# A change to a kernel

A Trainium2 kernel in Tile. Each change is traced through the code before it is run; then its result is given, and at the end why.

## The inputs

The reference program's inputs, by name, type and shape:

~~~text
L0_attn_x: float32 [1, 1024, 512]
L0_attn_Wq: float32 [4096, 512]
L0_attn_Wk: float32 [1024, 512]
L0_attn_Wv: float32 [1024, 512]
L0_attn_Wo: float32 [512, 4096]
L0_attn_q_norm_w: float32 [128]
L0_attn_k_norm_w: float32 [128]
L0_ffn_gate_w: int32 [512, 1792]
L0_ffn_gate_z: int32 [4, 1792]
L0_ffn_gate_s: float32 [4, 1792]
L0_ffn_up_w: int32 [512, 1792]
L0_ffn_up_z: int32 [4, 1792]
L0_ffn_up_s: float32 [4, 1792]
L0_ffn_down_w: int32 [1792, 512]
L0_ffn_down_z: int32 [14, 512]
L0_ffn_down_s: float32 [14, 512]
~~~

## The kernel

This version passes the check below.

~~~python
import math
from contextlib import ExitStack
import numpy as np
import concourse.bass as bass
import concourse.tile as tile
from concourse import mybir
from concourse.masks import make_identity
from concourse._compat import with_exitstack
F32 = mybir.dt.float32
F32R = mybir.dt.float32r
F16 = mybir.dt.float16
BF16 = mybir.dt.bfloat16
I32 = mybir.dt.int32
AF = mybir.ActivationFunctionType
ALU = mybir.AluOpType
AX = mybir.AxisListType
PSUM = bass.MemoryType.PSUM
DRAM = bass.MemoryType.DRAM
P = 128
S = 1024
DM = 512
H = 32
HKV = 8
NH = 4
HD = 128
FF = 1792
NI = FF // P
NT = S // P
HT = NT // 2
KT = DM // P
WARM = 40
QB = 256
NQT = QB // P
MAGIC = 0x5F3759DF
Q_SCALE = 2.0**11
P_SCALE = 2.0**14
V_SCALE = 2.0**14
FIRST_ORDER = (3, 2, 1, 0)
ORDER = (2, 3, 0, 1)
LAST_ORDER = (2, 3, 1, 0)
AV_LAG = 9
FINISH_BLOCK = 3
KEYS_BLOCK = 2
VALUES_BLOCK = 3
WO_SPLIT = 6
WO_LOAD = 10
GATE_LOADS = [25, 26, 28, 30]
GATE_SUMS = [27, 28, 30, 31]
GATE_STEP = 2
PF_BUFS = 5
P16_BUFS = 4
_START = 2 ** (-(2 ** (-(math.log2(H) - 3))))
SLOPES = np.array([_START * _START**i for i in range(H)], dtype=np.float32)
@with_exitstack
def attention_gated_by_ffn_kernel(ctx, tc, x, gu_w, gu_z, gu_s, dn_w, dn_z, dn_s, wq, wkv, wo, qnw, knw, out):
    nc = tc.nc
    ve, se, ge, te, sp = nc.vector, nc.scalar, nc.gpsimd, nc.tensor, nc.sync
    const = ctx.enter_context(tc.tile_pool(name="const", bufs=1))
    dram = ctx.enter_context(tc.tile_pool(name="scratch", bufs=1, space=DRAM))
    psum = ctx.enter_context(tc.tile_pool(name="psum", bufs=2, space=PSUM))
    def ps2(name):
        return psum.tile([P, 2, 512], F32, tag="s", name=name)
    def ps1(tag, name):
        return psum.tile([P, 512], F32, tag=tag, name=name)
    def rsqrt_seed(v, y):
        ve.tensor_scalar(y.bitcast(I32), v.bitcast(I32), 1, None, ALU.logical_shift_right)
        ve.tensor_scalar(y.bitcast(I32), y.bitcast(I32), -1, MAGIC, ALU.mult, ALU.add)
    def rsqrt(pool, v, y, name, meanwhile):
        t = pool.tile([P, v.shape[1]], F32, name=f"{name}_t")
        se.activation(y, v, AF.Sqrt)
        meanwhile()
        ve.reciprocal(y, y)
        ve.scalar_tensor_tensor(t, v, -0.5, y, ALU.mult, ALU.mult)
        ve.tensor_tensor(t, t, y, ALU.mult)
        ve.scalar_tensor_tensor(y, t, 1.5, y, ALU.add, ALU.mult)
    def split_r(src, hi, lo, meanwhile=lambda: None):
        se.copy(hi, src)
        meanwhile()
        ve.tensor_tensor(lo, src, hi.bitcast(F32), ALU.subtract)
    def mm3(ps, lhs, rhs, first, last):
        (lh, ll), (rh, rl) = lhs, rhs
        te.matmul(ps, lhsT=lh, rhs=rh, start=first, stop=False)
        te.matmul(ps, lhsT=lh, rhs=rl, start=False, stop=False)
        te.matmul(ps, lhsT=ll, rhs=rh, start=False, stop=last)
    ident = const.tile([P, P], F32, name="ident")
    make_identity(nc, ident)
    ones_bf = const.tile([P, P], BF16, name="ones_bf")
    ve.memset(ones_bf, 1.0)
    rv = const.tile([P, HKV], F32, name="rv")
    wn = const.tile([P, HD], F32, name="wn")
    cs = const.tile([P, 1], F32, name="cs")
    rc = const.tile([P, 1], F32, name="rc")
    kd = [dram.tile([NT, P, 2 * HD], F16, name=f"kd{g}") for g in range(HKV)]
    vd = [dram.tile([P, NT, 2 * HD], F16, name=f"vd{g}") for g in range(HKV)]
    qd = [dram.tile([NT, P, 2 * NH * HD], F16, name=f"qd{g}") for g in range(HKV)]
    ald = [dram.tile([1, 2 * HD], F32, name=f"ald{i}") for i in range(HKV // 2)]
    gd = dram.tile([NT, P, DM], F32, name="gd")
    left = ExitStack()
    xp = left.enter_context(tc.tile_pool(name="xnT", bufs=1))
    xth = xp.tile([P, KT, S], F32R, name="xth")
    xtl = xp.tile([P, KT, S], F32R, name="xtl")
    wp = left.enter_context(tc.tile_pool(name="w", bufs=1))
    wide = ctx.enter_context(tc.tile_pool(name="wide", bufs=2, side="right"))
    ffn = ExitStack()
    fp = ffn.enter_context(tc.tile_pool(name="ffn", bufs=1, side="right"))
    h = fp.tile([P, NI, S], F32, name="h")
    gp = ffn.enter_context(tc.tile_pool(name="gu", bufs=2, side="right"))
    gu_raw, gu_hl = {}, {}
    def gu_load(it):
        wi = gp.tile([P, KT, 256], I32, tag="wi", name=f"gui{it}")
        if it:
            sp.dma_start(wi, gu_w[it])
        else:
            sp.dma_start(wi[:, :, :P], gu_w[it][:, :, :P])
        zi = gp.tile([P, 256], I32, tag="zi", name=f"guz{it}")
        si = gp.tile([P, 256], F32, tag="si", name=f"gus{it}")
        sp.dma_start(zi, gu_z[:, it].unsqueeze(1).to_broadcast([KT, P // KT, 256]))
        sp.dma_start(si, gu_s[:, it].unsqueeze(1).to_broadcast([KT, P // KT, 256]))
        if not it:
            sp.dma_start(wi[:, :, P:], gu_w[it][:, :, P:])
        gu_raw[it] = (wi, zi, si)
    def gate_or_up(half):
        return slice(0, 256) if half is None else slice(half * P, half * P + P)
    def gu_subtract(it, half=None):
        if len(gu_raw[it]) == 3:
            gu_raw[it] += (gp.tile([P, KT, 256], F32, tag="wf", name=f"guf{it}"),)
        wi, zi, si, wf = gu_raw[it]
        c = gate_or_up(half)
        ve.tensor_tensor(wf[:, :, c], wi[:, :, c], zi[:, c].unsqueeze(1).to_broadcast(list(wf[:, :, c].shape)), ALU.subtract)
    def gu_scale(it, half=None):
        wi, zi, si, wf = gu_raw[it]
        c = gate_or_up(half)
        ge.tensor_tensor(wf[:, :, c], wf[:, :, c], si[:, c].unsqueeze(1).to_broadcast(list(wf[:, :, c].shape)), ALU.mult)
    def gu_dequant(it):
        gu_subtract(it)
        gu_scale(it)
    def gu_split(it, half=None, meanwhile=lambda: None):
        if it not in gu_hl:
            wh = gp.tile([P, KT, 256], F32R, tag="wh", name=f"guh{it}")
            wl = gp.tile([P, KT, 256], F32R, tag="wl", name=f"gul{it}")
            gu_hl[it] = (wh, wl)
        c = gate_or_up(half)
        wh, wl = gu_hl[it]
        split_r(gu_raw[it][3][:, :, c], wh[:, :, c], wl[:, :, c], meanwhile)
    def gu_products(it, tb, step=512):
        wh, wl = gu_hl[it]
        ps = ps2(f"gu_ps{it}_{tb}")
        for m in range(2):
            ws = slice(m * P, m * P + P)
            for c0 in range(0, 512, step):
                cols = slice(tb * 512 + c0, tb * 512 + c0 + step)
                early = step < 512 and tb + c0 == 0
                passes = ((wh, xth), (wh, xtl), (wl, xth)) if early else ((wh, xth), (wl, xth), (wh, xtl))
                for k, (w, xt) in enumerate(passes):
                    for j in range(KT):
                        te.matmul(
                            ps[:, m, c0 : c0 + step],
                            lhsT=w[:, j, ws],
                            rhs=xt[:, j, cols],
                            start=k + j == 0,
                            stop=k == 2 and j == KT - 1,
                        )
        return ps
    def gu_act(it, tb, ps):
        sg = gp.tile([P, 512], F32, tag="sg", name=f"sg{it}_{tb}")
        se.activation(sg, ps[:, 0, :], AF.Silu)
        ve.tensor_tensor(h[:, it, tb * 512 : tb * 512 + 512], sg, ps[:, 1, :], ALU.mult)
    mv = [const.tile([P, HT, 2], F32, name=f"mv{i}") for i in range(2)]
    rstd, xs, xn, xt_ps, st = {}, {}, {}, {}, {}
    def ln_load(t):
        if t < HT:
            xs[t] = gp.tile([P, DM], F32, tag="dsi" if t % 2 else "dzi", name=f"xs{t}")
        else:
            k = t - HT
            xs[t] = h[:, NI - 2 + k // 2, (k % 2) * DM : (k % 2 + 1) * DM]
        sp.dma_start(xs[t], x[t * P : (t + 1) * P, :])
    def ln_stats(t):
        st[t] = const.tile([P, 6], F32, tag="st", name=f"st{t}", bufs=3)
        ve.bn_stats(st[t], xs[t])
    def ln_moments(t):
        ve.bn_aggr(mv[t // HT][:, t % HT, :], st.pop(t))
    def ln_rstd(half, meanwhile=lambda: None):
        var = const.tile([P, HT], F32, name=f"var{half}")
        ve.tensor_scalar(var, mv[half][:, :, 1], 1e-5, None, ALU.add)
        rstd[half] = const.tile([P, HT], F32, name=f"rstd{half}")
        rsqrt(const, var, rstd[half], f"ln{half}", meanwhile)
    def ln_norm(t):
        half, r = divmod(t, HT)
        xn[t] = gp.tile([P, DM], F32, tag="hl" if t % 2 else "hh", name=f"xn{t}", bufs=3)
        ve.tensor_scalar(xn[t], xs[t], mv[half][:, r, 0:1], rstd[half][:, r : r + 1], ALU.subtract, ALU.mult)
    def ln_transpose(t):
        xt_ps[t] = ps1("o" if t % 2 else "m", f"xt_ps{t}").rearrange("p (j c) -> p j c", j=KT)
        src = xn[t].rearrange("p (c j) -> p j c", j=KT)
        for j in range(KT):
            te.transpose(xt_ps[t][:, j, :], src[:, j, :], ident)
    def ln_split(t):
        cols = slice(t * P, (t + 1) * P)
        split_r(xt_ps[t], xth[:, :, cols], xtl[:, :, cols])
    for t in range(HT):
        ln_load(t)
    gu_load(0)
    gu_load(1)
    for t in range(HT, NT):
        ln_load(t)
    warm = ps1("m", "warm")
    for i in range(WARM):
        te.transpose(warm[:, :P], ident, ident)
    for t in range(HT):
        ln_stats(t)
        if t:
            ln_moments(t - 1)
    ln_moments(HT - 1)
    ln_rstd(0, lambda: gu_subtract(0, 0))
    gu_scale(0, 0)
    for t in range(HT):
        ln_norm(t)
        ln_transpose(t)
    gu_subtract(0, 1)
    gu_scale(0, 1)
    gu_split(0, 0, lambda: (ln_split(0), ln_split(1)))
    ln_split(2)
    ln_split(3)
    gu_subtract(1, 0)
    gu_scale(1, 0)
    gu_split(0, 1)
    ps = gu_products(0, 0, 256)
    gu_subtract(1, 1)
    gu_scale(1, 1)
    gu_split(1, 0)
    for t in range(HT, NT):
        ln_stats(t)
        if t > HT:
            ln_moments(t - 1)
        if t == HT + 1:
            gu_split(1, 1)
    ln_moments(NT - 1)
    ln_rstd(1)
    for t in range(HT, NT):
        ln_norm(t)
    gu_act(0, 0, ps)
    ps = gu_products(1, 0)
    for t in range(HT, NT):
        ln_transpose(t)
        ln_split(t)
    gu_act(1, 0, ps)
    gu_load(2)
    gu_dequant(2)
    gu_act(0, 1, gu_products(0, 1, 256))
    gu_split(2)
    gu_act(1, 1, gu_products(1, 1))
    dn_raw, dn_w_hl, dn_h_hl = {}, {}, {}
    def dn_load(it):
        if it % 2 == 0:
            wi = gp.tile([P, 2, DM], I32, tag="wi", name=f"dni{it}")
            sp.dma_start(wi, dn_w[it * P : (it + 2) * P, :].rearrange("(t p) c -> p t c", p=P))
            wf = gp.tile([P, 2, DM], F32, tag="wf", name=f"dnf{it}")
            wh = gp.tile([P, 2, DM], F32R, tag="wh", name=f"dnh{it}")
            wl = gp.tile([P, 2, DM], F32R, tag="wl", name=f"dnl{it}")
            dn_raw["pair"] = (wi, wf, wh, wl)
        zi = gp.tile([P, DM], I32, tag="dzi", name=f"dnz{it}")
        si = gp.tile([P, DM], F32, tag="dsi", name=f"dns{it}")
        sp.dma_start(zi, dn_z[it].partition_broadcast(P))
        sp.dma_start(si, dn_s[it].partition_broadcast(P))
        dn_raw[it] = tuple(w[:, it % 2, :] for w in dn_raw["pair"]) + (zi, si)
    def dn_dequant(it):
        wi, wf, wh, wl, zi, si = dn_raw[it]
        ve.tensor_tensor(wf, wi, zi, ALU.subtract)
        ge.tensor_tensor(wf, wf, si, ALU.mult)
    def dn_split_w(it):
        wi, wf, wh, wl, zi, si = dn_raw.pop(it)
        split_r(wf, wh, wl)
        dn_w_hl[it] = (wh, wl)
    def dn_split_h(it, tb):
        hh = gp.tile([P, 512], F32R, tag="hh", name=f"hh{it}_{tb}", bufs=3)
        hl = gp.tile([P, 512], F32R, tag="hl", name=f"hl{it}_{tb}", bufs=3)
        split_r(h[:, it, tb * 512 : tb * 512 + 512], hh, hl)
        dn_h_hl[it, tb] = (hh, hl)
    qwb = wp.tile([P, HD], F32, name="qwb")
    kwb = wp.tile([P, HD], F32, name="kwb")
    wm = wp.tile([P, 1], F32, name="wm")
    def norm_weights():
        sp.dma_start(qwb, qnw.partition_broadcast(P))
        sp.dma_start(kwb, knw.partition_broadcast(P))
        ve.tensor_tensor(wn, qwb, kwb, ALU.mult)
        ve.tensor_reduce(wm, wn, AX.X, ALU.max, apply_absolute_value=True)
        ve.tensor_scalar(wm, wm, 1e-5, None, ALU.max)
        ve.tensor_scalar(cs, wm, 1.0 / (Q_SCALE * Q_SCALE * math.sqrt(HD)), None, ALU.mult)
        ve.reciprocal(rc, cs)
        ve.reciprocal(wm, wm)
        ve.tensor_scalar(wn, wn, wm, -Q_SCALE, ALU.mult, ALU.mult)
    clock, finishing = [0], {}
    def finish_step():
        for f in finishing.pop(clock[0], ()):
            f()
        clock[0] += 1
    def defer(steps, f):
        finishing.setdefault(clock[0] + steps, []).append(f)
    def spare(k, name):
        return ps2(name)[:, 0, :] if k else ps1("m", name)
    class Projection:
        def __init__(self, k, kind, i):
            self.k, self.kind, self.i, self.name = k, kind, i, f"{kind}{i}"
            self.n = NH if kind == "q" else 2
            self.f, self.ss, self.inv = {}, {}, {}
        def load(self, j):
            if j == 0:
                self.raw = wide.tile([P, KT, 512], F32, tag="wide", name=f"w{self.name}")
            sp.dma_start(self.raw[:, j], (wq if self.kind == "q" else wkv)[self.i, :, j])
        def squares(self):
            if self.kind == "kv":
                self.sq = wp.tile([P, KT, 256], BF16, tag="sq", name=f"sq{self.i}")
                se.activation(self.sq, self.raw[:, :, 256:512], AF.Square)
        def norms(self):
            if self.kind == "kv":
                pn = spare(self.k, f"n2_ps{self.i}")[:, :256]
                for j in range(KT):
                    te.matmul(pn, lhsT=ones_bf, rhs=self.sq[:, j, :], start=j == 0, stop=j == KT - 1)
                self.al = wp.tile([P, 256], F32, tag="al", name=f"al{self.i}")
                ve.tensor_scalar(self.al, pn, DM / V_SCALE**2, 1e-30, ALU.mult, ALU.max)
                rsqrt_seed(self.al, self.al)
        def scale(self):
            if self.kind == "kv":
                sp.dma_start(ald[self.i], self.al[0:1, :])
                wv = self.raw[:, :, 256:512]
                ve.tensor_tensor(wv, wv, self.al.unsqueeze(1).to_broadcast([P, KT, 256]), ALU.mult)
        def factors(self):
            if self.kind == "kv":
                self.ri = wp.tile([P, 2], F32, tag="ri", name=f"ri{self.i}")
                sp.dma_start(self.ri, ald[self.i].rearrange("o (i p) -> p (o i)", p=P))
        def undo(self):
            if self.kind == "kv":
                ve.reciprocal(self.ri, self.ri)
                ve.tensor_scalar(rv[:, 2 * self.i : 2 * self.i + 2], self.ri, 1.0 / P_SCALE, None, ALU.mult)
        def split(self, j):
            if j == 0:
                self.wh = wp.tile([P, KT, 512], F32R, tag="wh", name=f"wh_{self.name}", bufs=2)
                self.wl = wp.tile([P, KT, 512], F32R, tag="wl", name=f"wl_{self.name}", bufs=2)
            se.copy(self.wh[:, j], self.raw[:, j])
            ve.tensor_tensor(self.wl[:, j], self.raw[:, j], self.wh[:, j].bitcast(F32), ALU.subtract)
        def tile(self, t):
            n, half, r = self.n, t // HT, t % HT
            if r == 0:
                self.f[half] = fq.tile([P, HT, n, HD], F32, tag="f", name=f"f_{self.name}_{half}", bufs=3)
                self.ss[half] = fq.tile([P, HT, n], F32, tag="ss", name=f"ss_{self.name}_{half}", bufs=3)
                self.jk = wp.tile([P, NH, HD], BF16, tag="jk", name=f"jk_{self.name}_{half}")
            ps = ps1("o" if t % 2 else "m", f"ps_{self.name}_{t}")
            rows = slice(t * P, (t + 1) * P)
            for j in range(KT):
                mm3(ps, (xth[:, j, rows], xtl[:, j, rows]), (self.wh[:, j, :], self.wl[:, j, :]), j == 0, j == KT - 1)
            se.copy(self.f[half][:, r], ps[:, : n * HD].rearrange("p (g d) -> p g d", g=n))
            for i in range(n):
                se.activation(self.jk[:, i], ps[:, i * HD : (i + 1) * HD], AF.Square, accum_out=self.ss[half][:, r, i : i + 1])
            if self.kind == "kv":
                v16 = wp.tile([P, 2, 2, HD], F16, tag="v16", name=f"v16_{self.i}_{t}", bufs=3)
                vp = ps[:, 256:512].rearrange("p (g d) -> p g d", g=2)
                se.copy(v16[:, :, 0, :], vp)
                ve.tensor_tensor(v16[:, :, 1, :], vp, v16[:, :, 0, :], ALU.subtract)
                defer(1, lambda: self.store_values(t, v16))
        def store_values(self, t, v16):
            for i in range(2):
                sp.dma_start(vd[2 * self.i + i][:, t, :], v16[:, i].rearrange("p a d -> p (a d)"))
        def inverse(self, half):
            m = HT * self.n
            a = fq.tile([P, m], F32, tag="ms", name=f"ms_{self.name}_{half}")
            y = fq.tile([P, m], F32, tag="inv", name=f"inv_{self.name}_{half}")
            w = fq.tile([P, m], F32, tag="nwt", name=f"nwt_{self.name}_{half}")
            ve.tensor_scalar(a, self.ss[half].rearrange("p t g -> p (t g)"), 1.0 / HD, 1e-6, ALU.mult, ALU.add)
            rsqrt_seed(a, y)
            self.inv[half] = (y, a, w)
        def newton(self, half, last):
            y, a, w = self.inv[half]
            c = Q_SCALE if last and self.kind == "q" else 1.0
            ge.tensor_tensor(w, a, y, ALU.mult)
            ge.tensor_tensor(w, w, y, ALU.mult)
            ge.tensor_scalar(w, w, -0.5 * c, 1.5 * c, ALU.mult, ALU.add)
            ge.tensor_tensor(y, y, w, ALU.mult)
        def normalize(self, t):
            half, r, n = t // HT, t % HT, self.n
            f = self.f[half][:, r]
            ib = self.inv[half][0][:, n * r : n * r + n].unsqueeze(2).to_broadcast([P, n, HD])
            ge.tensor_tensor(f, f, ib, ALU.mult)
        def halves(self, t):
            f = self.f[t // HT][:, t % HT]
            n = self.n
            if self.kind == "q":
                a16 = fq.tile([P, 2, n, HD], F16, tag="a16", name=f"q16_{self.i}_{t}", bufs=5)
                hi, lo = a16[:, 0], a16[:, 1]
            else:
                a16 = fq.tile([P, 2, 2, HD], F16, tag="a16", name=f"k16_{self.i}_{t}", bufs=5)
                hi, lo = a16[:, :, 0, :], a16[:, :, 1, :]
                ve.tensor_tensor(f, f, wn.unsqueeze(1).to_broadcast([P, 2, HD]), ALU.mult)
            ve.tensor_copy(hi, f)
            ve.tensor_tensor(lo, f, hi, ALU.subtract)
            defer(2 if self.k == len(projections) - 1 else 1, lambda: self.transposed(t, a16))
        def transposed(self, t, a16):
            tr = fq.tile([P, 2 * self.n, P], F16, tag="tr", name=f"tr_{self.name}_{t}", bufs=5)
            sp.dma_start_transpose(tr, a16.rearrange("p a g d -> p (a g d)"))
            defer(4 if self.k == len(projections) - 1 else 2, lambda: self.store(t, tr))
        def store(self, t, tr):
            if self.kind == "q":
                sp.dma_start(qd[self.i][t], tr.rearrange("p c t -> p (c t)"))
            else:
                for i in range(2):
                    sp.dma_start(kd[2 * self.i + i][t], tr[:, 2 * i : 2 * i + 2].rearrange("p c t -> p (c t)"))
    projections = []
    for pr in range(HKV // 2):
        for kind, i in (("kv", pr), ("q", 2 * pr), ("q", 2 * pr + 1)):
            projections.append(Projection(len(projections), kind, i))
    def prepare(k, t):
        if k < len(projections):
            p = projections[k]
            if t == 0:
                p.squares()
            elif t == 1:
                p.norms()
            elif t == 3:
                p.scale()
            elif t == 5:
                p.factors()
            elif t == 7:
                p.undo()
            if p.kind == "q" and 2 <= t < 6:
                p.split(t - 2)
            elif p.kind == "kv" and 4 <= t < 6:
                p.split(2 * t - 8)
                p.split(2 * t - 7)
    for it in range(2, NI):
        if it < 2 + 2 * KT:
            projections[(it - 2) // KT].load((it - 2) % KT)
        elif it == 2 + 2 * KT:
            norm_weights()
        if NI - 5 <= it < NI - 1:
            prepare(0, it - NI + 5)
        if it + 1 < NI:
            gu_load(it + 1)
            gu_dequant(it + 1)
        else:
            dn_load(0)
            dn_load(1)
            dn_dequant(0)
        gu_act(it, 0, gu_products(it, 0))
        if it + 1 < NI:
            gu_split(it + 1)
        else:
            dn_split_w(0)
            dn_split_h(0, 0)
        gu_act(it, 1, gu_products(it, 1))
    acc = {}
    for it in range(NI):
        for tb in range(2):
            if it == 0 and tb == 0:
                acc[0] = [ps1("o" if i % 2 else "m", f"dn_ps0_{i}") for i in range(4)]
            elif it == 0:
                pair = [ps2(f"dn_ps1_{i}") for i in range(2)]
                acc[1] = [pair[i // 2][:, i % 2, :] for i in range(4)]
            if tb == 0:
                if it + 2 < NI:
                    dn_load(it + 2)
                dn_split_h(it, 1)
                if it + 1 < NI:
                    dn_dequant(it + 1)
            elif it + 1 < NI:
                dn_split_h(it + 1, 0)
                dn_split_w(it + 1)
            wh, wl = dn_w_hl[it]
            hh, hl = dn_h_hl.pop((it, tb))
            for i in range(4):
                c = slice(i * P, i * P + P)
                mm3(acc[tb][i], (hh[:, c], hl[:, c]), (wh, wl), it == 0, it == NI - 1)
            if it >= NI - 4 and tb:
                prepare(0, 8 - NI + it)
            if it == NI - 1:
                for i in range(4):
                    go = h[:, i, tb * 512 : tb * 512 + 512]
                    se.activation(go, acc[tb][i], AF.Silu)
                    sp.dma_start(gd[tb * 4 + i], go)
    ffn.close()
    fq = ctx.enter_context(tc.tile_pool(name="finish", bufs=2, side="right"))
    ap1 = ctx.enter_context(tc.tile_pool(name="attn1", bufs=2, side="right"))
    nrel = ap1.tile([P, S], F32, name="nrel", bufs=1)
    ge.iota(nrel, pattern=[[-1, S]], base=S - P, channel_multiplier=1, allow_small_or_imprecise_dtypes=True)
    ge.affine_select(nrel, nrel, pattern=[[-1, S]], compare_op=ALU.is_ge, fill=1e20, base=S - P, channel_multiplier=1)
    def queue_half(p, half):
        last = p is projections[-1]
        def due(steps, i, f):
            t = half * HT + i
            c = TILES - early + BS * (NB * (1 + t // 2) + FINISH_BLOCK) + 4 * (t % 2) if last else clock[0] + i
            finishing.setdefault(c + steps, []).append(f)
        due(0, 0, lambda: p.inverse(half))
        for i in range(3):
            due((i + 1) // 2, 0, lambda i=i: p.newton(half, i == 2))
        for i in range(HT):
            t = half * HT + i
            due(4, i, lambda t=t: p.halves(t))
            due(2, i, lambda t=t: p.normalize(t))
    NB = S // QB
    blocks = [(g, qb) for g in range(HKV) for qb in (FIRST_ORDER if g == 0 else ORDER if g < HKV - 1 else LAST_ORDER)]
    units = [(g, qb, hh) for g, qb in blocks for hh in range(NH)]
    kT, vT, qT, woh, wol = {}, {}, {}, {}, {}
    trel, pT, oT, wor = {}, {}, {}, {}
    def load_keys(g):
        kT[g] = ap1.tile([P, NT, 2, P], F16, tag="kT", name=f"kT{g}")
        sp.dma_start(kT[g].rearrange("p t a k -> p t (a k)"), kd[g].rearrange("t p c -> p t c"))
    def load_values(g):
        vT[g] = ap1.tile([P, NT, 2, HD], F16, tag="vT", name=f"vT{g}")
        sp.dma_start(vT[g].rearrange("p t a d -> p t (a d)"), vd[g])
    def load_queries(g, qb):
        qT[g, qb] = ap1.tile([P, NQT, 2, NH, P], F16, tag="qT", name=f"qT{g}_{qb}")
        sp.dma_start(
            qT[g, qb].rearrange("p t a g q -> p t (a g q)"), qd[g][qb * NQT : (qb + 1) * NQT].rearrange("t p c -> p t c")
        )
    def load_wo(g, i):
        wor[g, i] = late[0].tile([P, DM], F32, tag="wor", name=f"wor{g}_{i}", bufs=2)
        sp.dma_start(wor[g, i], wo[(g * NH + i) * HD : (g * NH + i + 1) * HD, :])
    def split_wo(g, i):
        woh[g, i] = late[0].tile([P, DM], F32R, tag="woh", name=f"woh{g}_{i}", bufs=5)
        wol[g, i] = late[0].tile([P, DM], F32R, tag="wol", name=f"wol{g}_{i}", bufs=5)
        raw = wor.pop((g, i))
        se.copy(woh[g, i], raw)
        ge.tensor_tensor(wol[g, i], raw, woh[g, i].bitcast(F32), ALU.subtract)
    def relative(u):
        g, qb, hh = units[u]
        w = QB * (qb + 1)
        trel[u] = ap1.tile([P, S], F32, tag="trel", name=f"trel{u}")
        ge.tensor_scalar(trel[u][:, S - w :], nrel[:, S - w :], rc, float(SLOPES[g * NH + hh]), ALU.mult, ALU.mult)
    s_ps, pf, rows16, p16, av_ps, op_ps = {}, {}, {}, {}, {}, {}
    def scores(u, qt):
        g, qb, hh = units[u]
        w = (NQT * qb + qt + 1) * P
        ps = ps2(f"s{u}_{qt}").rearrange("p a c -> p (a c)")
        q = qT[g, qb][:, qt]
        for c0 in range(0, w, 512):
            c1 = min(w, c0 + 512)
            kt = kT[g][:, c0 // P : c1 // P]
            mm3(ps[:, c0:c1], (q[:, 0, hh, :], q[:, 1, hh, :]), (kt[:, :, 0, :], kt[:, :, 1, :]), True, True)
        s_ps[u, qt] = ps[:, :w]
    def exponentials(u, qt):
        ps = s_ps.pop((u, qt))
        w = ps.shape[1]
        if qt == 0:
            rows16[u] = [ap1.tile([P, NQT], F32, tag=f"row{k}", name=f"row{k}_{u}", bufs=4) for k in range(4)]
        least, total, inverse, scale = rows16[u]
        p = ap1.tile([P, S], F32, tag="pf", name=f"pf{u}_{qt}", bufs=PF_BUFS)[:, :w]
        c = slice(qt, qt + 1)
        ve.tensor_tensor_reduce(p, ps, trel[u][:, S - w :], cs, 3e38, ALU.add, ALU.min, least[:, c])
        se.activation(p, p, AF.Exp, bias=least[:, c], scale=-1.0, accum_out=total[:, c])
        pf[u, qt] = p.rearrange("p (t k) -> p t k", k=P)
    def split_hi(u, qt):
        least, total, inverse, scale = rows16[u]
        if qt == 0:
            ve.reciprocal(inverse, total)
            se.activation(scale, inverse, AF.Copy, scale=P_SCALE)
        nk = pf[u, qt].shape[1]
        p16[u, qt] = ap1.tile([P, NT, 2, P], F16, tag="p16", name=f"p16_{u}_{qt}", bufs=P16_BUFS)[:, :nk]
        se.activation(p16[u, qt][:, :, 0, :], pf[u, qt], AF.Copy, scale=scale[:, qt : qt + 1])
    def split_lo(u, qt):
        p, h16 = pf.pop((u, qt)), p16.pop((u, qt))
        nk = p.shape[1]
        if qt == 0:
            pool, tag = (wide, "wide") if u % 4 < 2 else (late[0], "pT")
            pT[u] = pool.tile([P, NT, 2, QB], F16, tag=tag, name=f"pT{u}", bufs=2)
        hi, lo, scale = h16[:, :, 0, :], h16[:, :, 1, :], rows16[u][3][:, qt : qt + 1]
        ve.scalar_tensor_tensor(lo, p, scale, hi, ALU.mult, ALU.subtract)
        sp.dma_start_transpose(
            pT[u][:, :nk, :, qt * P : qt * P + P].rearrange("p t a q -> p (t a) q"), h16.rearrange("p t a k -> p (t a k)")
        )
    def values(u, part, between):
        g, qb, hh = units[u]
        nk = NQT * (qb + 1)
        if part == 0:
            av_ps[u] = ps1("o", f"av{u}")[:, :QB]
        ps = av_ps[u]
        per = nk // NQT
        for kt in range(part * per, part * per + per):
            if kt % per == per - 1:
                between()
            c0 = max(0, kt - NQT * qb) * P
            mm3(
                ps[:, c0:],
                (vT[g][:, kt, 0, :], vT[g][:, kt, 1, :]),
                (pT[u][:, kt, 0, c0:], pT[u][:, kt, 1, c0:]),
                kt == 0,
                kt == nk - 1,
            )
    def heads_hi(u):
        oh = late[0].tile([P, QB], F32R, tag="oh", name=f"oh{u}", bufs=8)
        ol = late[0].tile([P, QB], F32R, tag="ol", name=f"ol{u}", bufs=8)
        g = units[u][0]
        se.activation(oh, av_ps[u], AF.Copy, scale=rv[:, g : g + 1])
        oT[u] = (oh, ol)
    def heads_lo(u):
        oh, ol = oT[u]
        g = units[u][0]
        ve.scalar_tensor_tensor(ol, av_ps.pop(u), rv[:, g : g + 1], oh.bitcast(F32), ALU.mult, ALU.subtract)
    nb = len(units) // NH
    def out_proj(b, i, part):
        if part == 0:
            op_ps[b, i] = last_ps[i] if b == nb - 1 else ps1("m", f"op{b}_{i}")
        oh, ol = oT[b * NH + part]
        g = blocks[b][0]
        cols = slice(i * P, i * P + P)
        mm3(op_ps[b, i], (oh[:, cols], ol[:, cols]), (woh[g, part], wol[g, part]), part == 0, part == NH - 1)
    gates = {}
    def gate_load(b):
        g, qb = blocks[b]
        gx = fq.tile([P, 2, NQT, DM], F32, tag="f", name=f"gx{qb}", bufs=3)
        t0 = qb * NQT
        sp.dma_start(gx[:, 0], gd[t0 : t0 + NQT].rearrange("t p c -> p t c"))
        sp.dma_start(gx[:, 1], x[t0 * P : (t0 + NQT) * P, :].rearrange("(t p) c -> p t c", p=P))
        gates[b] = gx
    def gate_partial(b, i):
        g, qb = blocks[b]
        gx, yt = gates[b], y_[0][:, qb * NQT + i, :]
        ge.tensor_tensor(yt, yt, gx[:, 0, i], ALU.mult)
        ge.tensor_tensor(yt, yt, gx[:, 1, i], ALU.add)
    def accumulate(b, i):
        g, qb = blocks[b]
        ps = op_ps.pop((b, i))
        t = qb * NQT + i
        yt = y_[0][:, t, :]
        if g == 0:
            ve.tensor_copy(yt, ps)
        elif g < HKV - 1:
            ve.tensor_tensor(yt, yt, ps, ALU.add)
        else:
            gt = gates[b][:, 0, i]
            ve.tensor_tensor(gt, gt, ps, ALU.mult)
            (ge if (b, i) == (nb - 2, NQT - 1) else ve).tensor_tensor(gt, gt, yt, ALU.add)
            sp.dma_start(out[t * P : (t + 1) * P, :], gt)
    order = [(u, qt) for u in range(len(units)) for qt in range(NQT)]
    nn, BS = len(order), NH * NQT
    late, y_ = [], []
    TILES = NT * len(projections)
    def at(n):
        return order[n] if 0 <= n < nn else None
    def step(n):
        nonlocal last_ps
        if n < nn:
            u, qt = order[n]
            g, qb, hh = units[u]
            if qt == 0 and u + 1 < len(units):
                relative(u + 1)
            b = u // NH
            if qt == 0 and hh == 1 and b + 1 < nb:
                load_queries(*blocks[b + 1])
            if qt == 0 and hh == 3 and g + 1 < HKV:
                if b % NB == KEYS_BLOCK:
                    load_keys(g + 1)
                elif b % NB == VALUES_BLOCK:
                    load_values(g + 1)
            scores(u, qt)
        done = at(n - AV_LAG - 1)
        done = done[0] if done and done[1] == NQT - 1 else None
        if done is not None:
            heads_hi(done)
        for stage, lag in ((exponentials, 1), (split_hi, NQT + 1), (split_lo, NQT + 2)):
            if at(n - lag):
                stage(*at(n - lag))
        if done is not None:
            heads_lo(done)
        b, r = divmod(n - AV_LAG - BS - 2, BS)
        if 0 <= b < nb - 1 and r % NH == NH - 1 and n < nn + AV_LAG + 1:
            accumulate(b, r // NH)
        finish_step()
        m = n - AV_LAG - BS - 1
        def project():
            b, r = divmod(m, BS)
            if 0 <= b < nb - 1:
                out_proj(b, *divmod(r, NH))
        if at(n - AV_LAG):
            values(*at(n - AV_LAG), project)
        else:
            project()
        if done is not None and done // NH == nb - 1:
            if done % NH == 0:
                last_ps = [ps2(f"op_last{i}")[:, 0, :] for i in range(NQT)]
            for i in range(NQT):
                out_proj(nb - 1, i, done % NH)
            if done % NH == NH - 1:
                accumulate(nb - 2, NQT - 1)
                for i in range(NQT):
                    accumulate(nb - 1, i)
        b, r = divmod(n - AV_LAG, BS)
        if r == 2 and b in GATE_LOADS:
            gate_load(nb - NB + GATE_LOADS.index(b))
        if b in GATE_SUMS and 0 <= r - GATE_STEP < NQT:
            gate_partial(nb - NB + GATE_SUMS.index(b), r - GATE_STEP)
        for lead, act in ((WO_SPLIT, split_wo), (WO_LOAD, load_wo)):
            w, r = divmod(m + lead, NB * BS)
            if 0 <= w < HKV and r in range(0, 2 * NH, 2):
                act(w, r // 2)
    last_ps = None
    early = 0
    for k, p in enumerate(projections):
        if k == len(projections) - 3:
            load_keys(0)
            load_values(0)
            load_queries(*blocks[0])
            relative(0)
        for t in range(NT):
            prepare(k + 1, t)
            if k + 2 < len(projections) and t < KT:
                projections[k + 2].load(t)
            p.tile(t)
            finish_step()
            if t % HT == HT - 1:
                queue_half(p, t // HT)
            if k >= len(projections) - 2 and t % 2 == 0:
                step(early)
                early += 1
    left.close()
    late.append(ctx.enter_context(tc.tile_pool(name="attn2", bufs=2)))
    y_.append(late[0].tile([P, NT, DM], F32, name="y", bufs=1))
    for n in range(early, nn + AV_LAG + 1):
        step(n)
def kernel(**inputs):
    import concourse.bacc as bacc
    from concourse.bass_utils import run_bass_kernel_spmd
    a = {n: np.asarray(v) for n, v in inputs.items()}
    gu = np.stack([a["L0_ffn_gate_w"].reshape(P, KT, NI, P), a["L0_ffn_up_w"].reshape(P, KT, NI, P)], axis=3)
    wq = a["L0_attn_Wq"].T.reshape(P, KT, HKV, NH * HD)
    wk = a["L0_attn_Wk"].T.reshape(P, KT, HKV // 2, 2 * HD)
    wv = a["L0_attn_Wv"].T.reshape(P, KT, HKV // 2, 2 * HD)
    def pairs(n):
        return np.stack([a[f"L0_ffn_gate_{n}"].reshape(KT, NI, P), a[f"L0_ffn_up_{n}"].reshape(KT, NI, P)], axis=2).reshape(KT, NI, 2 * P)
    laid = {
        "x": a["L0_attn_x"].reshape(S, DM),
        "gu_w": gu.transpose(2, 0, 1, 3, 4).reshape(NI, P, KT, 2 * P),
        "gu_z": pairs("z"),
        "gu_s": pairs("s"),
        "dn_w": a["L0_ffn_down_w"],
        "dn_z": a["L0_ffn_down_z"],
        "dn_s": a["L0_ffn_down_s"],
        "wq": wq.transpose(2, 0, 1, 3),
        "wkv": np.concatenate([wk, wv], axis=3).transpose(2, 0, 1, 3),
        "wo": a["L0_attn_Wo"].T,
        "qnw": a["L0_attn_q_norm_w"],
        "knw": a["L0_attn_k_norm_w"],
    }
    nc = bacc.Bacc("TRN2", target_bir_lowering=False, num_devices=1)
    arrays, args = {}, []
    for name, v in laid.items():
        v = np.ascontiguousarray(v)
        arrays[f"in_{name}"] = v
        args.append(nc.dram_tensor(f"in_{name}", v.shape, mybir.dt.from_np(v.dtype), kind="ExternalInput").ap())
    args.append(nc.dram_tensor("out_y", (S, DM), F32, kind="ExternalOutput").ap())
    ET = mybir.EngineType
    with tile.TileContext(nc) as tc, tc.manual_schedule(engines={ET.PE, ET.DVE, ET.Activation, ET.Pool, ET.SP}):
        attention_gated_by_ffn_kernel(tc, *args)
    r = run_bass_kernel_spmd(nc, [arrays], core_ids=[0])
    return np.asarray(r.results[0]["out_y"]).reshape(1, S, DM)
~~~

## The check

Each version is built for the chip and then run in the instruction-level simulator with its race detector on. The run must end, and the outputs must be finite and agree with the reference within bounds. A version can fail by a data race, a semaphore race, a deadlock, NaN or inf, wrong values, a read of memory that it has not written, or a refusal by the build. The simulator fills memory that was never written with NaN and refuses most reads of bytes that still belong to an earlier tile. Tile gives a tile its slot at its first write; tiles of one tag take their slots in the order in which the code first writes them, while other ready work may be reordered; a deadlock over slots is found when the kernel is built.

## Change 1, to the kernel above

~~~diff
--- before.py
+++ after.py
@@ -57,11 +57,11 @@
     ve, se, ge, te, sp = nc.vector, nc.scalar, nc.gpsimd, nc.tensor, nc.sync
     const = ctx.enter_context(tc.tile_pool(name="const", bufs=1))
     dram = ctx.enter_context(tc.tile_pool(name="scratch", bufs=1, space=DRAM))
-    psum = ctx.enter_context(tc.tile_pool(name="psum", bufs=2, space=PSUM))
+    psum = []
     def ps2(name):
-        return psum.tile([P, 2, 512], F32, tag="s", name=name)
+        return psum[0].tile([P, 2, 512], F32, tag="s", name=name)
     def ps1(tag, name):
-        return psum.tile([P, 512], F32, tag=tag, name=name)
+        return psum[0].tile([P, 512], F32, tag=tag, name=name)
     def rsqrt_seed(v, y):
         ve.tensor_scalar(y.bitcast(I32), v.bitcast(I32), 1, None, ALU.logical_shift_right)
         ve.tensor_scalar(y.bitcast(I32), y.bitcast(I32), -1, MAGIC, ALU.mult, ALU.add)
@@ -90,6 +90,7 @@
     wn = const.tile([P, HD], F32, name="wn")
     cs = const.tile([P, 1], F32, name="cs")
     rc = const.tile([P, 1], F32, name="rc")
+    gsT = const.tile([P, NI, 2, KT], F32, name="gsT")
     kd = [dram.tile([NT, P, 2 * HD], F16, name=f"kd{g}") for g in range(HKV)]
     vd = [dram.tile([P, NT, 2 * HD], F16, name=f"vd{g}") for g in range(HKV)]
     qd = [dram.tile([NT, P, 2 * NH * HD], F16, name=f"qd{g}") for g in range(HKV)]
@@ -105,66 +106,111 @@
     fp = ffn.enter_context(tc.tile_pool(name="ffn", bufs=1, side="right"))
     h = fp.tile([P, NI, S], F32, name="h")
     gp = ffn.enter_context(tc.tile_pool(name="gu", bufs=2, side="right"))
-    gu_raw, gu_hl = {}, {}
+    fpsum = ffn.enter_context(tc.tile_pool(name="ffn_psum", bufs=4, space=PSUM))
+    def pair(name):
+        return fpsum.tile([P, 2, 512], F32, tag="pair", name=name)
+    gu_raw, gu_int = {}, {}
+    z16 = gp.tile([NI, KT * 256], F16, name="z16", bufs=1)
+    pick = gp.tile([NI, NI, P], F16, name="pick", bufs=1)
+    def gu_zeros():
+        zt = gp.tile([NI, KT, 256], I32, tag="wi", name="zt", bufs=3)
+        sp.dma_start(zt, gu_z.rearrange("k n c -> n k c"))
+        ge.tensor_copy(pick, ident[:NI, :NI].unsqueeze(2).to_broadcast([NI, NI, P]))
+        ge.tensor_copy(z16, zt.rearrange("n k c -> n (k c)"))
     def gu_load(it):
-        wi = gp.tile([P, KT, 256], I32, tag="wi", name=f"gui{it}")
+        wi = gp.tile([P, KT, 256], I32, tag="wi", name=f"gui{it}", bufs=3)
         if it:
             sp.dma_start(wi, gu_w[it])
         else:
-            sp.dma_start(wi[:, :, :P], gu_w[it][:, :, :P])
-        zi = gp.tile([P, 256], I32, tag="zi", name=f"guz{it}")
-        si = gp.tile([P, 256], F32, tag="si", name=f"gus{it}")
-        sp.dma_start(zi, gu_z[:, it].unsqueeze(1).to_broadcast([KT, P // KT, 256]))
-        sp.dma_start(si, gu_s[:, it].unsqueeze(1).to_broadcast([KT, P // KT, 256]))
-        if not it:
-            sp.dma_start(wi[:, :, P:], gu_w[it][:, :, P:])
-        gu_raw[it] = (wi, zi, si)
-    def gate_or_up(half):
-        return slice(0, 256) if half is None else slice(half * P, half * P + P)
-    def gu_subtract(it, half=None):
-        if len(gu_raw[it]) == 3:
-            gu_raw[it] += (gp.tile([P, KT, 256], F32, tag="wf", name=f"guf{it}"),)
-        wi, zi, si, wf = gu_raw[it]
-        c = gate_or_up(half)
-        ve.tensor_tensor(wf[:, :, c], wi[:, :, c], zi[:, c].unsqueeze(1).to_broadcast(list(wf[:, :, c].shape)), ALU.subtract)
-    def gu_scale(it, half=None):
-        wi, zi, si, wf = gu_raw[it]
-        c = gate_or_up(half)
-        ge.tensor_tensor(wf[:, :, c], wf[:, :, c], si[:, c].unsqueeze(1).to_broadcast(list(wf[:, :, c].shape)), ALU.mult)
-    def gu_dequant(it):
-        gu_subtract(it)
-        gu_scale(it)
-    def gu_split(it, half=None, meanwhile=lambda: None):
-        if it not in gu_hl:
-            wh = gp.tile([P, KT, 256], F32R, tag="wh", name=f"guh{it}")
-            wl = gp.tile([P, KT, 256], F32R, tag="wl", name=f"gul{it}")
-            gu_hl[it] = (wh, wl)
-        c = gate_or_up(half)
-        wh, wl = gu_hl[it]
-        split_r(gu_raw[it][3][:, :, c], wh[:, :, c], wl[:, :, c], meanwhile)
-    def gu_products(it, tb, step=512):
-        wh, wl = gu_hl[it]
-        ps = ps2(f"gu_ps{it}_{tb}")
+            for m in range(2):
+                sp.dma_start(wi[:, :, m * P : m * P + P], gu_w[it][:, :, m * P : m * P + P])
+        gu_raw[it] = wi
+    def gu_spread(it):
+        ps = pair(f"z_ps{it}")
+        for k in range(2):
+            te.matmul(ps[:, k, :], lhsT=pick[:, it, :], rhs=z16[:, k * 512 : k * 512 + 512], start=True, stop=True)
+        gu_raw[it, "z"] = ps.rearrange("p a c -> p (a c)").rearrange("p (k c) -> p k c", k=KT)
+    def gu_subtract(it, m=None):
+        if it not in gu_int:
+            gu_int[it] = gp.tile([P, KT, 256], F32R, tag="wq", name=f"guq{it}", bufs=3)
+        c = slice(0, 256) if m is None else slice(m * P, m * P + P)
+        ve.tensor_tensor(gu_int[it][:, :, c], gu_raw[it][:, :, c], gu_raw[it, "z"][:, :, c], ALU.subtract)
+    gu_sums, behind = {}, []
+    def gu_scaled(unit, m, j, ps):
+        it, tb = unit
+        w = ps.shape[1]
+        if j == 0:
+            two = wp.tile([P, 2, S], F32, tag=("wh", "wl")[m], name=f"g{m}_{it}_{tb}", bufs=2)
+            for i in range(2):
+                gu_sums[unit, m, 2 * i] = two[:, i, :w]
+        a = gu_sums[unit, m, j - j % 2]
+        scale = gsT[:, it, m, j : j + 1]
+        if j % 2 == 0:
+            se.activation(a, ps, AF.Copy, scale=scale)
+        else:
+            ve.scalar_tensor_tensor(a, ps, scale, a, ALU.mult, ALU.add)
+    def gu_total(unit, m):
+        a = gu_sums[unit, m, 0]
+        ge.tensor_tensor(a, a, gu_sums.pop((unit, m, 2)), ALU.add)
+    def gu_gate(unit):
+        a = gu_sums[unit, 0, 0]
+        se.activation(a, a, AF.Silu)
+    def gu_h(unit):
+        it, tb = unit
+        cols = slice(0, S) if tb is None else slice(tb * 512, tb * 512 + 512)
+        ve.tensor_tensor(h[:, it, cols], gu_sums.pop((unit, 0, 0)), gu_sums.pop((unit, 1, 0)), ALU.mult)
+    def gu_finish(k):
+        if behind:
+            (gu_gate, gu_h)[k](behind[0])
+    def gu_unit(it, tb, subtract=None, first=False, halfway=lambda: None):
+        unit = (it, tb)
+        w = gu_int[it]
+        if subtract is not None:
+            gu_spread(subtract)
+        gu_finish(0)
         for m in range(2):
             ws = slice(m * P, m * P + P)
-            for c0 in range(0, 512, step):
-                cols = slice(tb * 512 + c0, tb * 512 + c0 + step)
-                early = step < 512 and tb + c0 == 0
-                passes = ((wh, xth), (wh, xtl), (wl, xth)) if early else ((wh, xth), (wl, xth), (wh, xtl))
-                for k, (w, xt) in enumerate(passes):
-                    for j in range(KT):
-                        te.matmul(
-                            ps[:, m, c0 : c0 + step],
-                            lhsT=w[:, j, ws],
-                            rhs=xt[:, j, cols],
-                            start=k + j == 0,
-                            stop=k == 2 and j == KT - 1,
-                        )
-        return ps
-    def gu_act(it, tb, ps):
-        sg = gp.tile([P, 512], F32, tag="sg", name=f"sg{it}_{tb}")
-        se.activation(sg, ps[:, 0, :], AF.Silu)
-        ve.tensor_tensor(h[:, it, tb * 512 : tb * 512 + 512], sg, ps[:, 1, :], ALU.mult)
+            banks = {}
+            for j in range(KT):
+                if tb is None:
+                    banks[j] = pair(f"gu_ps{it}_{m}_{j}")
+                    for x in (xth, xtl):
+                        for k in range(2):
+                            te.matmul(
+                                banks[j][:, k, :], lhsT=w[:, j, ws], rhs=x[:, j, k * 512 : k * 512 + 512], start=x is xth, stop=x is xtl
+                            )
+                    banks[j] = banks[j].rearrange("p a c -> p (a c)")
+                else:
+                    if j % 2 == 0:
+                        both = pair(f"gu_ps{it}_{tb}_{m}_{j}")
+                    banks[j] = both[:, j % 2, :]
+                    if not (first and m == 0):
+                        for x in (xth, xtl):
+                            te.matmul(
+                                banks[j], lhsT=w[:, j, ws], rhs=x[:, j, tb * 512 : tb * 512 + 512], start=x is xth, stop=x is xtl
+                            )
+                    elif j == KT - 1:
+                        for c in (0, 256):
+                            for x in (xth, xtl):
+                                for i in range(KT):
+                                    te.matmul(
+                                        banks[i][:, c : c + 256], lhsT=w[:, i, ws], rhs=x[:, i, c : c + 256], start=x is xth, stop=x is xtl
+                                    )
+                if m == 0 and j == 1 and subtract is not None:
+                    gu_subtract(subtract)
+                    if subtract + 3 < NI:
+                        gu_load(subtract + 3)
+                if not (first and m == 0):
+                    gu_scaled(unit, m, j, banks[j])
+                elif j == KT - 1:
+                    for i in range(KT):
+                        gu_scaled(unit, m, i, banks[i])
+                if m == 0 and j == 1:
+                    gu_finish(1)
+            gu_total(unit, m)
+            if m == 0:
+                halfway()
+        behind[:] = [unit]
     mv = [const.tile([P, HT, 2], F32, name=f"mv{i}") for i in range(2)]
     rstd, xs, xn, xt_ps, st = {}, {}, {}, {}, {}
     def ln_load(t):
@@ -187,75 +233,74 @@
     def ln_norm(t):
         half, r = divmod(t, HT)
         xn[t] = gp.tile([P, DM], F32, tag="hl" if t % 2 else "hh", name=f"xn{t}", bufs=3)
+        if half:
+            if r == 0:
+                shift = const.tile([P, HT], F32, name="shift")
+                ve.scalar_tensor_tensor(shift, mv[half][:, :, 0], -1.0, rstd[half], ALU.mult, ALU.mult)
+                xn["shift"] = shift
+            se.activation(xn[t], xs[t], AF.Identity, bias=xn["shift"][:, r : r + 1], scale=rstd[half][:, r : r + 1])
+            return
         ve.tensor_scalar(xn[t], xs[t], mv[half][:, r, 0:1], rstd[half][:, r : r + 1], ALU.subtract, ALU.mult)
     def ln_transpose(t):
-        xt_ps[t] = ps1("o" if t % 2 else "m", f"xt_ps{t}").rearrange("p (j c) -> p j c", j=KT)
-        src = xn[t].rearrange("p (c j) -> p j c", j=KT)
+        if t % 2 == 0:
+            xt_ps["pair"] = pair(f"xt_ps{t}")
+        xt_ps[t] = xt_ps["pair"][:, t % 2, :].rearrange("p (j c) -> p j c", j=KT)
         for j in range(KT):
-            te.transpose(xt_ps[t][:, j, :], src[:, j, :], ident)
+            te.transpose(xt_ps[t][:, j, :], xn[t][:, j * P : j * P + P], ident)
     def ln_split(t):
         cols = slice(t * P, (t + 1) * P)
         split_r(xt_ps[t], xth[:, :, cols], xtl[:, :, cols])
+    sp.dma_start(gsT, gu_s.rearrange("p n m k -> p (n m k)"))
     for t in range(HT):
         ln_load(t)
+        if t == 1:
+            gu_zeros()
     gu_load(0)
-    gu_load(1)
     for t in range(HT, NT):
         ln_load(t)
-    warm = ps1("m", "warm")
+    gu_load(1)
+    gu_load(2)
+    warm = pair("warm")[:, 0, :]
     for i in range(WARM):
         te.transpose(warm[:, :P], ident, ident)
+    gu_spread(0)
     for t in range(HT):
         ln_stats(t)
         if t:
             ln_moments(t - 1)
     ln_moments(HT - 1)
     ln_rstd(0, lambda: gu_subtract(0, 0))
-    gu_scale(0, 0)
     for t in range(HT):
         ln_norm(t)
         ln_transpose(t)
     gu_subtract(0, 1)
-    gu_scale(0, 1)
-    gu_split(0, 0, lambda: (ln_split(0), ln_split(1)))
-    ln_split(2)
-    ln_split(3)
-    gu_subtract(1, 0)
-    gu_scale(1, 0)
-    gu_split(0, 1)
-    ps = gu_products(0, 0, 256)
-    gu_subtract(1, 1)
-    gu_scale(1, 1)
-    gu_split(1, 0)
+    for t in range(HT):
+        ln_split(t)
+    gu_load(3)
+    gu_unit(0, 0, 1, True)
     for t in range(HT, NT):
         ln_stats(t)
         if t > HT:
             ln_moments(t - 1)
-        if t == HT + 1:
-            gu_split(1, 1)
     ln_moments(NT - 1)
     ln_rstd(1)
+    gu_unit(1, 0, 2)
     for t in range(HT, NT):
         ln_norm(t)
-    gu_act(0, 0, ps)
-    ps = gu_products(1, 0)
+    gu_unit(2, 0, halfway=lambda: [ln_transpose(t) for t in range(HT, NT)])
     for t in range(HT, NT):
-        ln_transpose(t)
         ln_split(t)
-    gu_act(1, 0, ps)
-    gu_load(2)
-    gu_dequant(2)
-    gu_act(0, 1, gu_products(0, 1, 256))
-    gu_split(2)
-    gu_act(1, 1, gu_products(1, 1))
+    gu_unit(0, 1)
+    gu_unit(1, 1)
+    gu_unit(2, 1, 3)
     dn_raw, dn_w_hl, dn_h_hl = {}, {}, {}
     def dn_load(it):
         if it % 2 == 0:
-            wi = gp.tile([P, 2, DM], I32, tag="wi", name=f"dni{it}")
+            wi = gp.tile([P, 2, DM], I32, tag="wi", name=f"dni{it}", bufs=3)
             sp.dma_start(wi, dn_w[it * P : (it + 2) * P, :].rearrange("(t p) c -> p t c", p=P))
-            wf = gp.tile([P, 2, DM], F32, tag="wf", name=f"dnf{it}")
-            wh = gp.tile([P, 2, DM], F32R, tag="wh", name=f"dnh{it}")
-            wl = gp.tile([P, 2, DM], F32R, tag="wl", name=f"dnl{it}")
+            wf = wi.bitcast(F32)
+            wh = gp.tile([P, 2, DM], F32R, tag="wq", name=f"dnh{it}", bufs=3)
+            wl = gp.tile([P, 2, DM], F32R, tag="dwl", name=f"dnl{it}")
             dn_raw["pair"] = (wi, wf, wh, wl)
         zi = gp.tile([P, DM], I32, tag="dzi", name=f"dnz{it}")
         si = gp.tile([P, DM], F32, tag="dsi", name=f"dns{it}")
@@ -296,7 +341,7 @@
     def defer(steps, f):
         finishing.setdefault(clock[0] + steps, []).append(f)
     def spare(k, name):
-        return ps2(name)[:, 0, :] if k else ps1("m", name)
+        return ps2(name)[:, 0, :] if k else pair(name)[:, 0, :]
     class Projection:
         def __init__(self, k, kind, i):
             self.k, self.kind, self.i, self.name = k, kind, i, f"{kind}{i}"
@@ -424,35 +469,28 @@
             elif p.kind == "kv" and 4 <= t < 6:
                 p.split(2 * t - 8)
                 p.split(2 * t - 7)
-    for it in range(2, NI):
-        if it < 2 + 2 * KT:
-            projections[(it - 2) // KT].load((it - 2) % KT)
-        elif it == 2 + 2 * KT:
+    for it in range(3, NI):
+        if it < 3 + 2 * KT:
+            projections[(it - 3) // KT].load((it - 3) % KT)
+        elif it == 3 + 2 * KT:
             norm_weights()
+        gu_unit(it, None, it + 1 if it + 1 < NI else None)
         if NI - 5 <= it < NI - 1:
             prepare(0, it - NI + 5)
-        if it + 1 < NI:
-            gu_load(it + 1)
-            gu_dequant(it + 1)
-        else:
+        if it == NI - 1:
             dn_load(0)
             dn_load(1)
             dn_dequant(0)
-        gu_act(it, 0, gu_products(it, 0))
-        if it + 1 < NI:
-            gu_split(it + 1)
-        else:
+            gu_finish(0)
+            gu_finish(1)
             dn_split_w(0)
             dn_split_h(0, 0)
-        gu_act(it, 1, gu_products(it, 1))
     acc = {}
     for it in range(NI):
         for tb in range(2):
-            if it == 0 and tb == 0:
-                acc[0] = [ps1("o" if i % 2 else "m", f"dn_ps0_{i}") for i in range(4)]
-            elif it == 0:
-                pair = [ps2(f"dn_ps1_{i}") for i in range(2)]
-                acc[1] = [pair[i // 2][:, i % 2, :] for i in range(4)]
+            if it == 0:
+                two = [pair(f"dn_ps{tb}_{i}") for i in range(2)]
+                acc[tb] = [two[i // 2][:, i % 2, :] for i in range(4)]
             if tb == 0:
                 if it + 2 < NI:
                     dn_load(it + 2)
@@ -475,6 +513,7 @@
                     se.activation(go, acc[tb][i], AF.Silu)
                     sp.dma_start(gd[tb * 4 + i], go)
     ffn.close()
+    psum.append(ctx.enter_context(tc.tile_pool(name="psum", bufs=2, space=PSUM)))
     fq = ctx.enter_context(tc.tile_pool(name="finish", bufs=2, side="right"))
     ap1 = ctx.enter_context(tc.tile_pool(name="attn1", bufs=2, side="right"))
     nrel = ap1.tile([P, S], F32, name="nrel", bufs=1)
@@ -717,22 +756,21 @@
     import concourse.bacc as bacc
     from concourse.bass_utils import run_bass_kernel_spmd
     a = {n: np.asarray(v) for n, v in inputs.items()}
-    gu = np.stack([a["L0_ffn_gate_w"].reshape(P, KT, NI, P), a["L0_ffn_up_w"].reshape(P, KT, NI, P)], axis=3)
-    wq = a["L0_attn_Wq"].T.reshape(P, KT, HKV, NH * HD)
-    wk = a["L0_attn_Wk"].T.reshape(P, KT, HKV // 2, 2 * HD)
-    wv = a["L0_attn_Wv"].T.reshape(P, KT, HKV // 2, 2 * HD)
-    def pairs(n):
-        return np.stack([a[f"L0_ffn_gate_{n}"].reshape(KT, NI, P), a[f"L0_ffn_up_{n}"].reshape(KT, NI, P)], axis=2).reshape(KT, NI, 2 * P)
+    gu = np.stack([a["L0_ffn_gate_w"].reshape(KT, P, NI, P), a["L0_ffn_up_w"].reshape(KT, P, NI, P)], axis=3)
+    gs = np.stack([a["L0_ffn_gate_s"].reshape(KT, NI, P), a["L0_ffn_up_s"].reshape(KT, NI, P)], axis=2)
+    wq = a["L0_attn_Wq"].T.reshape(KT, P, HKV, NH * HD)
+    wk = a["L0_attn_Wk"].T.reshape(KT, P, HKV // 2, 2 * HD)
+    wv = a["L0_attn_Wv"].T.reshape(KT, P, HKV // 2, 2 * HD)
     laid = {
         "x": a["L0_attn_x"].reshape(S, DM),
-        "gu_w": gu.transpose(2, 0, 1, 3, 4).reshape(NI, P, KT, 2 * P),
-        "gu_z": pairs("z"),
-        "gu_s": pairs("s"),
+        "gu_w": gu.transpose(2, 1, 0, 3, 4).reshape(NI, P, KT, 2 * P),
+        "gu_z": np.stack([a["L0_ffn_gate_z"].reshape(KT, NI, P), a["L0_ffn_up_z"].reshape(KT, NI, P)], axis=2).reshape(KT, NI, 2 * P),
+        "gu_s": gs.transpose(3, 1, 2, 0),
         "dn_w": a["L0_ffn_down_w"],
         "dn_z": a["L0_ffn_down_z"],
         "dn_s": a["L0_ffn_down_s"],
-        "wq": wq.transpose(2, 0, 1, 3),
-        "wkv": np.concatenate([wk, wv], axis=3).transpose(2, 0, 1, 3),
+        "wq": wq.transpose(2, 1, 0, 3),
+        "wkv": np.concatenate([wk, wv], axis=3).transpose(2, 1, 0, 3),
         "wo": a["L0_attn_Wo"].T,
         "qnw": a["L0_attn_q_norm_w"],
         "knw": a["L0_attn_k_norm_w"],
~~~

### Trace

1. Inventory, in diff order.
 - `psum` becomes a list; `ps1`/`ps2` index `psum[0]`.
 - `gsT` [128,14,2,4] F32 joins `const`.
 - `fpsum`: tag `pair`, 4 slots of [P,2,512] F32. New `z16`, `pick`; `wi` gets 3 slots; `wq` has 3.
 - `gu_spread`, `gu_subtract`, `gu_scaled`, `gu_total`, `gu_gate`, `gu_h`, `gu_unit` replace the float dequantization and split. Partial sums sit in `wp` tags `wh`/`wl`.
 - The second half of `ln_norm` moves to ScalarE; `ln_transpose` reads contiguous 128-column blocks.
 - Start order, main loop, `dn_load` (in-place `wf`, tag `dwl`), `spare` and `acc` are altered.
 - `psum` opens after `ffn.close()`; the host layouts go from (P,KT) to (KT,P).

2. Host layouts. Row order was 4p+j and is now 128j+p. `xn[t][:, j * P : j * P + P]` transposes features 128j+p onto partition p, block j. `gu` reshaped (KT,P,NI,P), stacked to (KT,P,NI,2,P) and transposed (2,1,0,3,4) gives (NI,P,KT,2,P), the same order. `wq` and `wkv` use transpose(2,1,0,3) from (KT,P,..), also the same. The old zero broadcast gave partition p group p//32, which is row//128; now the group is j. `gs` is (KT,NI,2,P), transposed to (P,NI,2,KT), so `gsT[:, it, m, j]` is the scale of output column p. Matmul output partitions are the columns of `w[:, j, ws]`, so a per-partition scale fits.

3. Zero points. `pick[n,i,p]` = ident[n,i]; `lhsT=pick[:, it, :]` is [14,128] and the rhs is [14,512], giving z16[it,c] on every partition. Two products fill two banks; (k c) with c=256 gives four groups. Small integers are exact in F16. `gu_subtract` has one PSUM input and one SBUF input, which the Trainium skill's PSUM page permits on VectorE. Integer differences survive F32R, so one weight with `xth` and `xtl` covers both passes.

4. Is the `gsT` DMA legal, a 4-D tile against a 2-D source? Both hold 128×112 elements. The old `zi` [128,256] took a source [4,32,256], so differing ranks are accepted by the builder. It is issued first on SP, before every read.

5. PSUM space: 4×4 KiB = 16 KiB, all 8 banks. Does any old `ps1`/`ps2` run before `psum.append`? `warm`, `xt_ps`, `acc` and `spare` with k=0 now use `pair`; `prepare(1, ..)` first runs in the projection loop, after the append. `ffn.close()` frees `fpsum` first; the new pool is 4+2+2 banks.

6. Slots of `pair`, in TensorE order: warm, z_ps0, xt0, xt2, z_ps1 (slot of warm), m0 j01 (z_ps0, read by both `gu_subtract(0, ..)`), m0 j23 (xt0, after `ln_split(0)`, `ln_split(1)`), m1 j01 (xt2), m1 j23 (z_ps1). The last needs `gu_subtract(1)`, issued on VectorE at m==0, j==1 ahead of the scaled sums. Every reader precedes the needy product in program order.

7. Unit (2,0): A, B, then `halfway` takes xt4 and xt6, then C in A's slot and D in B's. Both were emptied by m=0's `gu_scaled`. Unit (0,1) next needs a slot: C and D are read by m=1's `gu_scaled` and xt4 by `ln_split`, all issued before. Closed.

8. Middle trip it=7, `tb is None`: z_ps8, j0, j1, j2, j3. j3 needs the slot of z_ps8, released by `gu_subtract(8)` at j==1, which itself waits only for z_ps8 and an earlier DMA. m1 then reuses j0..j3 after the ACT/DVE sums. No cycle appears. Last trip it=13: `subtract` is None; `behind` is drained by the explicit `gu_finish(0)`, `gu_finish(1)` before `dn_split_h(0, 0)`.

9. Accumulation flags. In the `first` case, c=0 does start with xth and adds xtl for all i before c=256 starts. The second start clears the bank's bits, but the c=0 group is already complete and its data stays. Other i are other banks. In the ordinary case each bank has one start and one add.

10. Sums. `two` is [P,2,1024] F32 = 8 KiB, the size of the projection's `wh`. Even j writes by ScalarE, odd j adds by VectorE; keys 0 and 2 exist before `gu_total` pops 2. Unit n+2's `two` needs `gu_h(n)`, which runs inside unit n+1 at m0 j1. The final `gu_h(13)` precedes the projection's first `split`, in the down loop. Only width `:w` is read. GpSimd touches SBUF alone.

11. `wi`: zt, gui0, gui1; gui2 waits for the `z16` copy, whose DMA is earlier on SP. gui3 waits for both subtracts of 0, already in code. Then subtract k precedes load k+3, up to k=10 with load 13. `wq`: guq3 is first written in unit (2,1) and needs guq0, last read by unit (0,1), earlier. guq4 needs unit (1,1), guq5 unit (2,1). Order holds.

12. Down phase. `wf = wi.bitcast(F32)`: the subtract reads and writes the same 4-byte elements in place, then GpSimd scales and the split reads. Three `wi` slots cover dni0, dni2, dni4. `dnl4` needs dnl0, last read at it=1 and first overwritten at it=3. `acc` takes all four `pair` slots; the last other user, `norms`, ran at it=10 of the gate loop. Prepare steps 4 to 7 use no PSUM for a kv projection.

13. Layer norm, second half: `shift` = -mean·rstd, and Identity computes x·rstd+shift on ScalarE. xn6 needs xn0's `hh` slot, released by the earlier transposes. x tiles 4..7 lie in h rows 12 and 13, read long before `gu_h` writes those rows. The loop name `x` inside `gu_unit` is local, so `ln_load` and `gate_load` keep the input.

14. SBUF: old `gu` total 60 KiB; new 12+12+8+4+4+6+6+2+3.5 = 57.5 KiB. `const` grows 448 bytes. The total falls.

15. Weighing. No fault emerged. The riskiest new access is the `pair` rotation, where matmuls reuse banks holding zero points; `gu_subtract(subtract)`, issued at j==1 before the scaled sums, closes it. A residual risk is a builder rule on the I32-with-PSUM-F32 subtract into F32R, for which nothing printed shows a refusal. The forecast is that the version passes.

Verdict before the run: it passes the check (chance of passing: 86 in 100).

### Result

The version passed the check.

## Why change 1 passed

A near version deadlocked:

~~~text
DeadlockException: Deadlock detected!
Tile gui6_520 (needed by I-521, InstDMACopy from kernel.py::123) is waiting for a slot of tag 'wi' of pool 'gu' (bufs=3); all of that tag's slots are held by gui3_256, gui4_264, gui5_339.
Tile gu_ps2_0_0_0_398 (needed by I-399, InstMatmult from kernel.py::189) is waiting for a slot of tag 'pair' of pool 'ffn_psum' (bufs=4); all of that tag's slots are held by xt_ps4_371, xt_ps5_378, xt_ps6_385, xt_ps7_392.
If the tiles on a line above must be live at the same time, raise bufs= for their tag or give some of them another tag.
  line 783, in kernel: with tile.TileContext(nc) as tc, tc.manual_schedule(engines={ET.PE, ET.DVE, ET.Activation, ET.Pool, ET.SP}):
~~~

From that version to this one:

~~~diff
--- before.py
+++ after.py
@@ -163,5 +163,5 @@
         if behind:
             (gu_gate, gu_h)[k](behind[0])
-    def gu_unit(it, tb, subtract=None, first=False):
+    def gu_unit(it, tb, subtract=None, first=False, halfway=lambda: None):
         unit = (it, tb)
         w = gu_int[it]
@@ -209,4 +209,6 @@
                     gu_finish(1)
             gu_total(unit, m)
+            if m == 0:
+                halfway()
         behind[:] = [unit]
     mv = [const.tile([P, HT, 2], F32, name=f"mv{i}") for i in range(2)]
@@ -241,5 +243,7 @@
         ve.tensor_scalar(xn[t], xs[t], mv[half][:, r, 0:1], rstd[half][:, r : r + 1], ALU.subtract, ALU.mult)
     def ln_transpose(t):
-        xt_ps[t] = pair(f"xt_ps{t}")[:, 0, :].rearrange("p (j c) -> p j c", j=KT)
+        if t % 2 == 0:
+            xt_ps["pair"] = pair(f"xt_ps{t}")
+        xt_ps[t] = xt_ps["pair"][:, t % 2, :].rearrange("p (j c) -> p j c", j=KT)
         for j in range(KT):
             te.transpose(xt_ps[t][:, j, :], xn[t][:, j * P : j * P + P], ident)
@@ -284,6 +288,5 @@
     for t in range(HT, NT):
         ln_norm(t)
-        ln_transpose(t)
-    gu_unit(2, 0)
+    gu_unit(2, 0, halfway=lambda: [ln_transpose(t) for t in range(HT, NT)])
     for t in range(HT, NT):
         ln_split(t)
~~~

The tightest place is `gu_unit(2, 0)`, where the second half's transposes share the four `pair` slots with the products. In the near version `ln_transpose` ran before the unit and took one `pair` per t, so `xt_ps4` to `xt_ps7` held all four slots, as the message lists. Their only readers, the `ln_split` calls, stand after the unit. `gu_ps2_0_0_0` therefore waited for a slot whose release was queued behind `gu_scaled` work that needed that very product. The `gui6` line likely follows from it: `gui3` is released by `gu_subtract(3)`, which comes only in `gu_unit(2, 1, 3)`.

In this version `t % 2 == 0` puts two transposed tiles in one slot, and `halfway` runs after m=0. The transposes hold two slots; the two m=1 tiles take the two that m=0's `gu_scaled` emptied. `ln_split` then frees the others before `gu_unit(0, 1)`.

Moving without packing would still hold all four slots ahead of m=1 (not run). Packing without moving is not run either. The rule comes from the message and the code: a full tag must have a release that does not stand behind the waiting instruction. The near version was stopped in the build, so nothing reached a chip.

The trace in hindsight. The forecast was right. Step 7 decided it, counting A, B, xt4, xt6, C and D over four slots.

- Step 8, "waits only for z_ps8 and an earlier DMA": `guq8` also needs the `wq` slot of `guq5`, last read by unit 5.
- Step 12, "the last other user, norms": `gu_unit(13, None)` uses `pair` after it; its `gu_scaled` sums release those slots.
- Step 14, "`const` grows 448 bytes": `shift` adds 16, so 464 before padding.

Step 4 inferred DMA legality from the older `zi` load, and step 3 assumed integer differences survive F32R. The pass settles both for the check, and the builder doubt on the I32 and PSUM subtract; it settles nothing about the chip.

To carry over. When a change makes tiles of different stages share one PSUM tag, count at each first write the slots held, and check that the reader releasing the needed slot is not queued behind work that waits for that write.
